# Hand-synchronised graph-attention layer: LN1 and Q/K/V projection, masked softmax attention with split float32r scores, then output projection, LN2, MLP and final LN

A Trainium2 kernel in raw Bass, reviewed for correctness before it was run.

## The reference

~~~python
import numpy as np
import jax
import jax.numpy as jnp
def _softmax(x, axis=-1):
    return jax.nn.softmax(x, axis=axis)
def _gelu(x):
    return jax.nn.gelu(x, approximate=True)
def _silu(x):
    return jax.nn.silu(x)
def _sigmoid(x):
    return jax.nn.sigmoid(x)
def _layernorm(x, axis=-1, eps=1e-05):
    m = jnp.mean(x, axis=axis, keepdims=True)
    v = jnp.var(x, axis=axis, keepdims=True)
    return (x - m) / jnp.sqrt(v + eps)
def _scatter_add(tgt, idx, src, axis=0):
    return tgt.at[idx].add(src)
def _segment_sum(src, seg, n):
    return jax.ops.segment_sum(src, seg, n)
kernel_name = 'mk_adj_resnorm_d1_adj_r2_8d99d3'
def setup_inputs(seed: int=0):
    np.random.seed(seed)
    _w = jnp.asarray
    def _rec_inputs():
        import jax
        import jax.numpy as jnp
        _gk = jax.random.key(seed)
        x = -0.0005207 + 1.001 * jax.random.normal(jax.random.fold_in(_gk, 1), (2048, 256), jnp.float32)
        _a = jax.random.bernoulli(jax.random.fold_in(_gk, 2), 0.00195312, (2048, 2048))
        adj = _a.astype(jnp.int32)
        _nm = jnp.ones((2048,), dtype=bool)
        nodemask = jnp.where(_nm, 1.0, 0.0).astype(jnp.int32)
        return (x, adj, nodemask)
    x, adj, nodemask = _rec_inputs()
    def _L0_gnn_setup():
        import jax, jax.numpy as jnp
        import numpy as np
        D = 256
        H = 8
        HD = D // H
        EPS = 1e-05
        NEG = -1e+30
        def layer_norm(x, scale, bias):
            mu = jnp.mean(x, axis=-1, keepdims=True)
            var = jnp.mean(jnp.square(x - mu), axis=-1, keepdims=True)
            return (x - mu) * jax.lax.rsqrt(var + EPS) * scale + bias
        key = jax.random.key(seed)
        ks = jax.random.split(key, 16)
        S = T = 2048
        inp = {'h_source': jax.random.normal(ks[0], (S, D), jnp.float32), 'h_target': jax.random.normal(ks[1], (T, D), jnp.float32), 'edge_mask': jax.random.randint(ks[2], (T, S), 0, 2, jnp.int32), 'source_mask': jnp.ones((S,), jnp.int32), 'target_mask': jnp.ones((T,), jnp.int32), 'ln1_scale': jnp.ones((D,), jnp.float32), 'ln1_bias': jnp.zeros((D,), jnp.float32), 'Wq': jax.random.normal(ks[3], (D, D), jnp.float32) / np.sqrt(D), 'bq': jnp.zeros((D,), jnp.float32), 'Wk': jax.random.normal(ks[4], (D, D), jnp.float32) / np.sqrt(D), 'bk': jnp.zeros((D,), jnp.float32), 'Wv': jax.random.normal(ks[5], (D, D), jnp.float32) / np.sqrt(D), 'bv': jnp.zeros((D,), jnp.float32), 'Wo': jax.random.normal(ks[6], (D, D), jnp.float32) / np.sqrt(D), 'bo': jnp.zeros((D,), jnp.float32), 'ln2_scale': jnp.ones((D,), jnp.float32), 'ln2_bias': jnp.zeros((D,), jnp.float32), 'W1': jax.random.normal(ks[7], (D, 4 * D), jnp.float32) / np.sqrt(D), 'W2': jax.random.normal(ks[8], (4 * D, D), jnp.float32) / np.sqrt(4 * D)}
        return inp
    _L0_gnn_all = _L0_gnn_setup()
    _L0_gnn_in = {k: v for k, v in _L0_gnn_all.items() if k in ('h_target', 'ln1_scale', 'ln1_bias', 'Wq', 'bq', 'Wk', 'bk', 'Wv', 'bv', 'Wo', 'bo', 'ln2_scale', 'ln2_bias', 'W1', 'W2')}
    del _L0_gnn_all
    return {'x': x, 'adj': adj, 'nodemask': nodemask, 'L0_gnn_h_target': _L0_gnn_in['h_target'], 'L0_gnn_ln1_scale': _L0_gnn_in['ln1_scale'], 'L0_gnn_ln1_bias': _L0_gnn_in['ln1_bias'], 'L0_gnn_Wq': _L0_gnn_in['Wq'], 'L0_gnn_bq': _L0_gnn_in['bq'], 'L0_gnn_Wk': _L0_gnn_in['Wk'], 'L0_gnn_bk': _L0_gnn_in['bk'], 'L0_gnn_Wv': _L0_gnn_in['Wv'], 'L0_gnn_bv': _L0_gnn_in['bv'], 'L0_gnn_Wo': _L0_gnn_in['Wo'], 'L0_gnn_bo': _L0_gnn_in['bo'], 'L0_gnn_ln2_scale': _L0_gnn_in['ln2_scale'], 'L0_gnn_ln2_bias': _L0_gnn_in['ln2_bias'], 'L0_gnn_W1': _L0_gnn_in['W1'], 'L0_gnn_W2': _L0_gnn_in['W2']}
def reference(x, adj, nodemask, L0_gnn_h_target, L0_gnn_ln1_scale, L0_gnn_ln1_bias, L0_gnn_Wq, L0_gnn_bq, L0_gnn_Wk, L0_gnn_bk, L0_gnn_Wv, L0_gnn_bv, L0_gnn_Wo, L0_gnn_bo, L0_gnn_ln2_scale, L0_gnn_ln2_bias, L0_gnn_W1, L0_gnn_W2):
    import jax
    import jax.numpy as jnp
    def _L0_gnn_ref(h_source, h_target, edge_mask, source_mask, target_mask, ln1_scale, ln1_bias, Wq, bq, Wk, bk, Wv, bv, Wo, bo, ln2_scale, ln2_bias, W1, W2):
        import jax, jax.numpy as jnp
        import numpy as np
        D = 256
        H = 8
        HD = D // H
        EPS = 1e-05
        NEG = -1e+30
        def layer_norm(x, scale, bias):
            mu = jnp.mean(x, axis=-1, keepdims=True)
            var = jnp.mean(jnp.square(x - mu), axis=-1, keepdims=True)
            return (x - mu) * jax.lax.rsqrt(var + EPS) * scale + bias
        smask = (source_mask == 1)[:, None]
        tmask = (target_mask == 1)[:, None]
        hs = layer_norm(h_source, ln1_scale, ln1_bias)
        ht = layer_norm(h_target, ln1_scale, ln1_bias)
        hs = jnp.where(smask, hs, 0.0)
        ht = jnp.where(tmask, ht, 0.0)
        T, S = (ht.shape[0], hs.shape[0])
        q = (ht @ Wq + bq).reshape(T, H, HD) / jnp.sqrt(jnp.float32(HD))
        k = (hs @ Wk + bk).reshape(S, H, HD)
        v = (hs @ Wv + bv).reshape(S, H, HD)
        logits = jnp.einsum('thd,shd->hts', q, k)
        logits = jnp.where(edge_mask[None] != 0, logits, NEG)
        probs = jax.nn.softmax(logits, axis=-1)
        ctx = jnp.einsum('hts,shd->thd', probs, v).reshape(T, D)
        attn = ctx @ Wo + bo
        attn = jnp.where(tmask, attn, 0.0)
        ht = ht + attn
        ht = layer_norm(ht, ln2_scale, ln2_bias)
        ht = jnp.where(tmask, ht, 0.0)
        ff = jax.nn.gelu(ht @ W1) @ W2
        return ht + ff
    x = _layernorm(x + _L0_gnn_ref(x, L0_gnn_h_target, adj, nodemask, nodemask, L0_gnn_ln1_scale, L0_gnn_ln1_bias, L0_gnn_Wq, L0_gnn_bq, L0_gnn_Wk, L0_gnn_bk, L0_gnn_Wv, L0_gnn_bv, L0_gnn_Wo, L0_gnn_bo, L0_gnn_ln2_scale, L0_gnn_ln2_bias, L0_gnn_W1, L0_gnn_W2), axis=-1)
    return x
_drawn_inputs = setup_inputs
def setup_inputs(seed=0):
    import zlib
    import numpy as np
    out = dict(_drawn_inputs(seed))
    spreads = {'L0_gnn_ln1_scale': (1.0, 0.2),
     'L0_gnn_ln1_bias': (0.0, 0.1),
     'L0_gnn_bq': (0.0, 0.415),
     'L0_gnn_bk': (0.0, 0.8),
     'L0_gnn_bv': (0.0, 0.1),
     'L0_gnn_bo': (0.0, 0.1),
     'L0_gnn_ln2_scale': (1.0, 0.2),
     'L0_gnn_ln2_bias': (0.0, 0.1)}
    factors = {}
    for name, (base, spread) in spreads.items():
        noise = np.random.default_rng([zlib.crc32(name.encode()), seed]).standard_normal(out[name].shape)
        drawn = base * np.exp(spread * noise) if base else spread * noise
        out[name] = jnp.asarray(drawn.astype(out[name].dtype))
    for name, factor in factors.items():
        out[name] = (out[name] * factor).astype(out[name].dtype)
    return out
~~~

## The kernel

A first version; none has passed the check yet.

The kernel computes the whole layer in three phases on five engines, with every dependency carried by an explicit semaphore. Phase one normalises 512-row chunks, projects Q, K and V, and stacks high and low float32r parts so that one 96-row matmul gives near-fp32 scores. Phase two pipelines 128 (tile, head) units through scoring, masking, exponential, transposing and weighting, with a ring of four logits buffers. Phase three reloads the context and normalised target rows from DRAM and finishes the layer in pairs of tiles, reusing the logits and probability buffers for weights and temporaries.

~~~python
from contextlib import ExitStack
import concourse.bass as bass
from concourse import mybir
ALU = mybir.AluOpType
ACT = mybir.ActivationFunctionType
AX = mybir.AxisListType
F32 = mybir.dt.float32
F32R = mybir.dt.float32r
BF16 = mybir.dt.bfloat16
I32 = mybir.dt.int32
P = 128
EPS = 1e-5
NEG = -1e30
LOWEST = -3.0e38
ds = bass.ds
def graph_attention(nc, x, adj, nodemask, h_target, ln1_scale, ln1_bias, Wq, bq, Wk, bk, Wv, bv, Wo, bo,
                    ln2_scale, ln2_bias, W1, W2, out):
    N, D = x.shape
    H = 8
    HD = D // H
    DF = W1.shape[1]
    TILES = N // P
    DK = D // P
    FK = DF // P
    CH = 512
    CT = CH // P
    CHUNKS = N // CH
    HALF = N // 2
    HPG = 4
    GROUPS = H // HPG
    QUARTERS = 4
    LR = 4
    Q_SCALE = 1.0 / float(HD) ** 0.5
    STACK = 3 * HD
    ctx = ExitStack()
    with ctx:
        def sb(name, shape, dt=F32):
            return ctx.enter_context(nc.sbuf_tensor(name, shape, dt))
        def sem(name):
            return ctx.enter_context(nc.semaphore(name))
        ht_dram = nc.dram_tensor("ht_scratch", (N, D), F32).ap()
        ctx_dram = nc.dram_tensor("ctx_scratch", (N, D), F32).ap()
        k_stack = sb("k_stack", [STACK, H, N], F32R)
        q_stack = sb("q_stack", [STACK, H, P], F32R)
        q_hi = sb("q_hi", [P, DK, N], F32R)
        q_lo = sb("q_lo", [P, DK, N], F32R)
        v_all = sb("v_all", [P, TILES, D])
        adj_sb = sb("adj_sb", [P, N], I32)
        mask_sb = sb("mask_sb", [P, N], BF16)
        ident = sb("ident", [P, P])
        node = sb("node", [P, TILES])
        node_i = sb("node_i", [P, TILES], I32)
        stats = sb("stats", [P, 2, CT, 6])
        moments = sb("moments", [P, 2, CT, 2])
        var_eps = sb("var_eps", [P, 2, CT])
        rstd = sb("rstd", [P, 2, CT])
        minus_half = sb("minus_half", [P, CT])
        rowmax = sb("rowmax", [P, H, 2])
        negmax = sb("negmax", [P, H])
        sums = sb("sums", [P, H])
        recip = sb("recip", [P, HPG])
        ctx_part = sb("ctx_part", [P, HPG * P])
        ctx_sum = sb("ctx_sum", [P, HPG, HD])
        ctx_norm = sb("ctx_norm", [P, D])
        logits = sb("logits", [P, LR, N])
        probs_t = sb("probs_t", [P, 2, TILES, P])
        k_hi = sb("k_hi", [P, DK, CH], F32R)
        k_lo = sb("k_lo", [P, DK, CH], F32R)
        h_tok = logits[:, 0, :].rearrange("p (s c d) -> p s c d", s=2, c=CT)
        h_feat = logits[:, 1, :].rearrange("p (s k n) -> p s k n", s=2, k=DK)
        raw = logits[:, 2, 0:2 * DK * CH].rearrange("p (s k n) -> p s k n", s=2, k=DK)
        wqkv = logits[:, 3, 0:3 * DK * D].rearrange("p (w k n) -> p w k n", w=3, k=DK)
        ln1_bc = logits[:, 3, 3 * DK * D:3 * DK * D + 2 * D].rearrange("p (w n) -> p w n", w=2)
        bv_bc = probs_t[:, 0, 0:2, :].rearrange("p a b -> p (a b)")
        bqk = probs_t[:, 0, 2, 0:2 * DK].rearrange("p (w k) -> p w k", w=2)
        w1_sb = logits[:, 0, :].rearrange("p (k n) -> p k n", k=DK)
        w2_sb = logits[:, 1, :].rearrange("p (k n) -> p k n", k=FK)
        wo_sb = logits[:, 2, 0:DK * D].rearrange("p (k n) -> p k n", k=DK)
        bo_bc = logits[:, 2, 2 * D:3 * D]
        scale2_bc = logits[:, 2, 3 * D:4 * D]
        bias2_bc = logits[:, 2, 4 * D:5 * D]
        gelu_t = probs_t[:, 0, 0:FK, :]
        ctx_t = probs_t[:, 0, FK:FK + DK, :]
        h2_t = probs_t[:, 0, FK + DK:FK + 2 * DK, :]
        in3 = logits[:, 3, 0:6 * D].rearrange("p (r w n) -> p r w n", r=2, w=3)
        h2 = logits[:, 3, 6 * D:8 * D].rearrange("p (r n) -> p r n", r=2)
        res = probs_t[:, 1, 0:2, :].rearrange("p a b -> p (a b)")
        res2 = probs_t[:, 1, 2:4, :].rearrange("p a b -> p (a b)")
        y_out = probs_t[:, 1, 4:8, :].rearrange("p (r a) b -> p r (a b)", r=2)
        bank = [ctx.enter_context(nc.psum_tensor(f"bank{i}", [P, CH], F32)) for i in range(4)]
        score = [ctx.enter_context(nc.psum_tensor(f"score{i}", [P, HALF], F32)) for i in range(2)]
        turned = bank[0:2]
        ctx_ps = bank[2]
        back_ps = bank[3]
        def dram_tiles(a):
            return a.rearrange("(c t p) d -> p c t d", p=P, t=CT)
        weights_loaded = sem("weights_loaded")
        x_loaded = [sem(f"x_loaded{s}") for s in range(2)]
        zeroed = sem("zeroed")
        ident_ready = sem("ident_ready")
        node_ready = sem("node_ready")
        half_ready = sem("half_ready")
        stat_step = sem("stat_step")
        var_ready = sem("var_ready")
        rstd_ready = sem("rstd_ready")
        norm_step = sem("norm_step")
        ln1_done = sem("ln1_done")
        ht_saved = sem("ht_saved")
        h_turned = sem("h_turned")
        h_copied = sem("h_copied")
        projected = sem("projected")
        v_projected = sem("v_projected")
        raw_ready = sem("raw_ready")
        hi_ready = sem("hi_ready")
        lo_ready = sem("lo_ready")
        v_stored = sem("v_stored")
        k_stacked = sem("k_stacked")
        adj_loaded = sem("adj_loaded")
        mask_ready = sem("mask_ready")
        q_stacked = [sem(f"q_stacked{g}") for g in range(GROUPS)]
        scores_ready = sem("scores_ready")
        masked = sem("masked")
        negmax_ready = sem("negmax_ready")
        probs_ready = sem("probs_ready")
        quarter_turned = sem("quarter_turned")
        copied_act = sem("copied_act")
        copied_dve = sem("copied_dve")
        ctx_done = sem("ctx_done")
        ctx_copied = sem("ctx_copied")
        ctx_back = sem("ctx_back")
        ctx_step = sem("ctx_step")
        ctx_ready = sem("ctx_ready")
        ctx_saved = sem("ctx_saved")
        lone_waits = {eng.engine: sem(f"lone_waits_{n}") for n, eng in (("sp", nc.sync), ("dve", nc.vector))}
        weights3_loaded = sem("weights3_loaded")
        rows_loaded = [sem(f"rows_loaded{r}") for r in range(2)]
        ctxt_turned = sem("ctxt_turned")
        ctxt_copied = sem("ctxt_copied")
        attn_ready = sem("attn_ready")
        ln2_step = sem("ln2_step")
        rstd2_ready = sem("rstd2_ready")
        rstd3_ready = sem("rstd3_ready")
        h2_turned = sem("h2_turned")
        h2_copied = sem("h2_copied")
        hidden_ready = sem("hidden_ready")
        gelu_ready = sem("gelu_ready")
        ff_ready = sem("ff_ready")
        ln3_step = sem("ln3_step")
        y_saved = [sem(f"y_saved{r}") for r in range(2)]
        block = ctx.enter_context(nc.Block())
        UNITS = TILES * H
        N_WEIGHTS = 9
        N_WEIGHTS3 = 6
        STACK_DMAS = 3 * HPG
        def wait_alone(eng, semaphore, value):
            eng.wait_ge(semaphore, value)
            eng.sem_inc(lone_waits[eng.engine], 1)
        @block.sync
        def _(sp):
            sp.dma_start(node_i[:, :], nodemask.rearrange("(t p) -> p t", p=P), allow_slow_non_contiguous=True).then_inc(weights_loaded, 16)
            sp.dma_start(ln1_bc[:, 0, :], ln1_scale.partition_broadcast(P)).then_inc(weights_loaded, 16)
            sp.dma_start(ln1_bc[:, 1, :], ln1_bias.partition_broadcast(P)).then_inc(weights_loaded, 16)
            def load_x(s, c):
                src = dram_tiles(x if s == 0 else h_target)
                sp.dma_start(h_tok[:, s, :, :], src[:, c, :, :]).then_inc(x_loaded[s], 16)
            load_x(0, 0)
            load_x(1, 0)
            for w, a in enumerate((Wk, Wv, Wq)):
                sp.dma_start(wqkv[:, w, :, :], a.rearrange("(k p) n -> p k n", p=P)).then_inc(weights_loaded, 16)
            sp.dma_start(bv_bc, bv.partition_broadcast(P)).then_inc(weights_loaded, 16)
            for w, a in enumerate((bk, bq)):
                sp.dma_start(bqk[:, w, :], a.rearrange("(k p) -> p k", p=P), allow_slow_non_contiguous=True).then_inc(weights_loaded, 16)
            sp.dma_start(adj_sb[:, :], adj[0:P, :]).then_inc(adj_loaded, 16)
            def prepare(c, last):
                wait_alone(sp, ln1_done, 2 * CT * c + 2 * CT)
                sp.dma_start(dram_tiles(ht_dram)[:, c, :, :], h_tok[:, 1, :, :]).then_inc(ht_saved, 16)
                if not last:
                    for s in range(2):
                        wait_alone(sp, h_turned, 2 * c + s + 1)
                        if s == 1:
                            wait_alone(sp, ht_saved, 16 * (c + 1))
                        load_x(s, c + 1)
                wait_alone(sp, lo_ready, 2 * c + 1)
                for g, part in enumerate((k_hi, k_lo, k_hi)):
                    for q in range(HPG):
                        dst = k_stack[HD * g:HD * (g + 1), :, ds(c * CH, CH)].rearrange(
                            "p (k q) n -> p q k n", q=HPG)[:, q, :, :]
                        sp.dma_start(dst.bitcast(F32), part[HD * q:HD * (q + 1), :, :].bitcast(F32)).then_inc(k_stacked, 16)
            with sp.Fori(0, CHUNKS - 1) as c:
                prepare(c, False)
            prepare(CHUNKS - 1, True)
            def stack_q(t, g):
                for r, part in enumerate((q_hi, q_hi, q_lo)):
                    for q in range(HPG):
                        sp.dma_start(q_stack[HD * r:HD * (r + 1), g * HPG + q, :].bitcast(F32),
                                     part[HD * q:HD * (q + 1), g, ds(t * P, P)].bitcast(F32)).then_inc(q_stacked[g], 16)
            sp.wait_ge(lo_ready, 2 * CHUNKS)
            for g in range(GROUPS):
                stack_q(0, g)
            def attend(t, last):
                if not last:
                    wait_alone(sp, mask_ready, t + 1)
                    sp.dma_start(adj_sb[:, :], adj[ds((t + 1) * P, P), :]).then_inc(adj_loaded, 16)
                    for g in range(GROUPS):
                        wait_alone(sp, scores_ready, 2 * (t * H + HPG * (g + 1)))
                        stack_q(t + 1, g)
                wait_alone(sp, ctx_ready, GROUPS * (t + 1))
                sp.dma_start(ctx_dram[ds(t * P, P), :], ctx_norm[:, :]).then_inc(ctx_saved, 16)
            with sp.Fori(0, TILES - 1) as t:
                attend(t, False)
            sp.wait_ge(quarter_turned, QUARTERS * UNITS)
            sp.dma_start(w1_sb, W1.rearrange("(k p) n -> p k n", p=P)).then_inc(weights3_loaded, 16)
            sp.dma_start(w2_sb, W2.rearrange("(k p) n -> p k n", p=P)).then_inc(weights3_loaded, 16)
            sp.dma_start(wo_sb, Wo.rearrange("(k p) n -> p k n", p=P)).then_inc(weights3_loaded, 16)
            for dst, a in ((bo_bc, bo), (scale2_bc, ln2_scale), (bias2_bc, ln2_bias)):
                sp.dma_start(dst, a.partition_broadcast(P)).then_inc(weights3_loaded, 16)
            attend(TILES - 1, True)
            sp.wait_ge(ctx_saved, 16 * TILES)
            sp.wait_ge(ht_saved, 16 * CHUNKS)
            def load_rows(t, r):
                for w, a in enumerate((ctx_dram, ht_dram, x)):
                    sp.dma_start(in3[:, r, w, :], a[ds(t * P, P), :]).then_inc(rows_loaded[r], 16)
            def save_rows(t, r):
                wait_alone(sp, ln3_step, 6 * t + 6)
                sp.dma_start(out[ds(t * P, P), :], y_out[:, r, :]).then_inc(y_saved[r], 16)
            load_rows(0, 0)
            load_rows(1, 1)
            def finish(i, last):
                for r in range(2):
                    save_rows(2 * i + r, r)
                    if not last:
                        load_rows(2 * i + 2 + r, r)
            with sp.Fori(0, TILES // 2 - 1) as i:
                finish(i, False)
            finish(TILES // 2 - 1, True)
            for r in range(2):
                sp.wait_ge(y_saved[r], 16 * (TILES // 2))
        @block.gpsimd
        def _(pool):
            pool.memset(ident[:, :], 0.0).then_inc(zeroed, 1)
            pool.wait_ge(zeroed, 1)
            pool.affine_select(out=ident[:, :], in_=ident[:, :], compare_op=ALU.not_equal, fill=1.0, base=0,
                               pattern=[[-1, P]], channel_multiplier=1).then_inc(ident_ready, 1)
            pool.memset(minus_half[:, :], -0.5).then_inc(half_ready, 1)
            pool.wait_ge(half_ready, 1)
            def rsqrt1(c):
                for s in range(2):
                    pool.wait_ge(var_ready, 2 * c + s + 1)
                    pool.tensor_tensor(rstd[:, s, :], var_eps[:, s, :], minus_half[:, :], ALU.pow).then_inc(rstd_ready, 1)
            with pool.Fori(0, CHUNKS) as c:
                rsqrt1(c)
            def rsqrt2(t):
                pool.wait_ge(ln2_step, 8 * t + 5)
                pool.tensor_tensor(rstd[:, 0, 0:1], var_eps[:, 0, 0:1], minus_half[:, 0:1], ALU.pow).then_inc(rstd2_ready, 1)
            def rsqrt3(t):
                pool.wait_ge(ln3_step, 6 * t + 5)
                pool.tensor_tensor(rstd[:, 1, 0:1], var_eps[:, 1, 0:1], minus_half[:, 0:1], ALU.pow).then_inc(rstd3_ready, 1)
            rsqrt2(0)
            with pool.Fori(0, TILES - 1) as t:
                rsqrt2(t + 1)
                rsqrt3(t)
            rsqrt3(TILES - 1)
        @block.tensor
        def _(pe):
            pe.wait_ge(ident_ready, 1)
            pe.wait_ge(weights_loaded, 16 * N_WEIGHTS)
            def turn_chunk(c, s):
                pe.wait_ge(ln1_done, 2 * CT * c + CT * (s + 1))
                if s == 1 or not isinstance(c, int) or c > 0:
                    pe.wait_ge(h_copied, 2 * (2 * c + s))
                for k in range(DK):
                    for t in range(CT):
                        mm = pe.transpose(bank[k][:, t * P:(t + 1) * P], h_tok[:, s, t, k * P:(k + 1) * P],
                                          ident[:, :])
                mm.then_inc(h_turned, 1)
            def project_t(c, s, w):
                pe.wait_ge(h_copied, 2 * (2 * c + s + 1))
                if s == 1 or not isinstance(c, int) or c > 0:
                    pe.wait_ge(raw_ready, 2 * c + s)
                for m in range(DK):
                    for k in range(DK):
                        mm = pe.matmul(bank[2 + m][:, :], wqkv[:, w, k, m * P:(m + 1) * P], h_feat[:, s, k, :],
                                       start=(k == 0), stop=(k == DK - 1))
                mm.then_inc(projected, 1)
            def project_v(c):
                if not isinstance(c, int) or c > 0:
                    pe.wait_ge(v_stored, c)
                for t in range(CT):
                    for k in range(DK):
                        mm = pe.matmul(score[0][:, t * D:(t + 1) * D], h_feat[:, 0, k, t * P:(t + 1) * P],
                                       wqkv[:, 1, k, :], start=(k == 0), stop=(k == DK - 1))
                mm.then_inc(v_projected, 1)
            def prepare(c):
                turn_chunk(c, 0)
                project_t(c, 0, 0)
                turn_chunk(c, 1)
                project_v(c)
                project_t(c, 1, 2)
            prepare(0)
            with pe.Fori(1, CHUNKS) as c:
                prepare(c)
            pe.wait_ge(k_stacked, 16 * STACK_DMAS * CHUNKS)
            pe.wait_ge(v_stored, CHUNKS)
            pe.wait_ge(raw_ready, 2 * CHUNKS)
            pe.wait_ge(h_copied, 4 * CHUNKS)
            def score_half(t, h, half, first):
                if half == 0 and h % HPG == 0:
                    pe.wait_ge(q_stacked[h // HPG], 16 * STACK_DMAS * (t + 1))
                if not first:
                    pe.wait_ge(masked, 2 * (t * H + h) - 1 + half)
                for n in range(HALF // CH):
                    col = half * HALF + n * CH
                    mm = pe.matmul(score[half][:, n * CH:(n + 1) * CH], q_stack[:, h, :],
                                   k_stack[:, h, col:col + CH], start=True, stop=True)
                mm.then_inc(scores_ready, 1)
            def turn_quarter(t, h, q, first):
                u = t * H + h
                if q == 0:
                    pe.wait_ge(probs_ready, u + 1)
                if not (first and q < 2):
                    pe.wait_ge(copied_act if q % 2 == 0 else copied_dve, 2 * u + q // 2)
                for i in range(4):
                    b = 4 * q + i
                    mm = pe.transpose(turned[q % 2][:, i * P:(i + 1) * P], logits[:, h % LR, b * P:(b + 1) * P],
                                      ident[:, :])
                mm.then_inc(quarter_turned, 1)
            def weigh_half(t, h, half, first_tile):
                u = t * H + h
                if half == 0:
                    pe.wait_ge(copied_act, 2 * u + 2)
                    pe.wait_ge(copied_dve, 2 * u + 2)
                    if h % HPG == 0 and not (first_tile and h == 0):
                        pe.wait_ge(ctx_copied, GROUPS * t + h // HPG)
                for k in range(2 * half, 2 * half + 2):
                    for j in range(HPG):
                        s = HPG * k + j
                        mm = pe.matmul(ctx_ps[HD * j:HD * (j + 1), (h % HPG) * P:(h % HPG + 1) * P],
                                       v_all[:, s, h * HD:(h + 1) * HD], probs_t[:, h % 2, s, :],
                                       start=(k == 0), stop=(k == TILES // HPG - 1), skip_group_check=True)
                if half == 1:
                    mm.then_inc(ctx_done, 1)
            def turn_back(n, first):
                pe.wait_ge(ctx_copied, n + 1)
                if not first:
                    pe.wait_ge(ctx_step, 2 * n - 1)
                for i in range(HPG):
                    mm = pe.transpose(back_ps[:, i * P:(i + 1) * P], ctx_part[:, i * P:(i + 1) * P], ident[:, :])
                mm.then_inc(ctx_back, 1)
            def attend(t):
                first = isinstance(t, int) and t == 0
                last = isinstance(t, int) and t == TILES - 1
                for h in range(H):
                    hs, ts = (h + 3) % H, t + (h + 3) // H
                    hw, tw = (h - 1) % H, t + (h - 1) // H
                    more = not (last and h + 3 >= H)
                    before = not (first and h == 0)
                    turn_quarter(t, h, 0, first and h == 0)
                    if before:
                        weigh_half(tw, hw, 0, first)
                    turn_quarter(t, h, 1, first and h == 0)
                    if more:
                        score_half(ts, hs, 0, False)
                    turn_quarter(t, h, 2, first and h == 0)
                    if before:
                        weigh_half(tw, hw, 1, first)
                    turn_quarter(t, h, 3, first and h == 0)
                    if more:
                        score_half(ts, hs, 1, False)
                    if h == 5:
                        turn_back(GROUPS * t, first)
                    if h == 1 and not first:
                        turn_back(GROUPS * t - 1, False)
            for h in range(3):
                for half in range(2):
                    score_half(0, h, half, h == 0)
            attend(0)
            with pe.Fori(1, TILES - 1) as t:
                attend(t)
            attend(TILES - 1)
            weigh_half(TILES - 1, H - 1, 0, False)
            weigh_half(TILES - 1, H - 1, 1, False)
            turn_back(GROUPS * TILES - 1, False)
            pe.wait_ge(weights3_loaded, 16 * N_WEIGHTS3)
            def out_project(t, r, n, first):
                pe.wait_ge(rows_loaded[r], 48 * n)
                if first:
                    pe.wait_ge(copied_dve, 2 * UNITS)
                    pe.wait_ge(copied_act, 2 * UNITS)
                else:
                    pe.wait_ge(ctxt_copied, t)
                for k in range(DK):
                    mm = pe.transpose(turned[0][:, k * P:(k + 1) * P], in3[:, r, 0, k * P:(k + 1) * P], ident[:, :])
                mm.then_inc(ctxt_turned, 1)
                if not first:
                    pe.wait_ge(ln2_step, 8 * t - 7)
                pe.wait_ge(ctxt_copied, t + 1)
                for k in range(DK):
                    mm = pe.matmul(turned[1][:, 0:D], ctx_t[:, k, :], wo_sb[:, k, :], start=(k == 0), stop=(k == DK - 1))
                mm.then_inc(attn_ready, 1)
            def turn_h2(t, r, first):
                pe.wait_ge(ln2_step, 8 * t + 8)
                if first:
                    pe.wait_ge(ctx_copied, GROUPS * TILES)
                else:
                    pe.wait_ge(h2_copied, t)
                for k in range(DK):
                    mm = pe.transpose(ctx_ps[:, k * P:(k + 1) * P], h2[:, r, k * P:(k + 1) * P], ident[:, :])
                mm.then_inc(h2_turned, 1)
            def mlp_in(t):
                pe.wait_ge(h2_copied, t + 1)
                if isinstance(t, int) and t == 0:
                    pe.wait_ge(masked, 2 * UNITS)
                else:
                    pe.wait_ge(gelu_ready, 2 * t)
                for f in range(FK):
                    for k in range(DK):
                        mm = pe.matmul(score[0][:, f * P:(f + 1) * P], w1_sb[:, k, f * P:(f + 1) * P], h2_t[:, k, :],
                                       start=(k == 0), stop=(k == DK - 1))
                    if f % 4 == 3:
                        mm.then_inc(hidden_ready, 1)
            def mlp_out(t):
                pe.wait_ge(gelu_ready, 2 * t + 2)
                if isinstance(t, int) and t == 0:
                    pe.wait_ge(ctx_ready, GROUPS * TILES)
                else:
                    pe.wait_ge(ln3_step, 6 * t - 5)
                for f in range(FK):
                    mm = pe.matmul(back_ps[:, 0:D], gelu_t[:, f, :], w2_sb[:, f, :], start=(f == 0), stop=(f == FK - 1))
                mm.then_inc(ff_ready, 1)
            out_project(0, 0, 1, True)
            turn_h2(0, 0, True)
            def finish(i, last):
                for r in range(2):
                    t = 2 * i + r
                    mlp_in(t)
                    more = not (last and r == 1)
                    if more:
                        out_project(t + 1, 1 - r, i + 1 + r, False)
                    mlp_out(t)
                    if more:
                        turn_h2(t + 1, 1 - r, False)
            finish(0, False)
            with pe.Fori(1, TILES // 2 - 1) as i:
                finish(i, False)
            finish(TILES // 2 - 1, True)
        @block.scalar
        def _(act):
            def copy_chunk(c, s):
                act.wait_ge(h_turned, 2 * c + s + 1)
                if not isinstance(c, int) or c > 0:
                    act.wait_ge(projected, 2 * (c - 1) + s + 1)
                    if s == 0:
                        act.wait_ge(v_projected, c)
                for k in range(DK):
                    act.copy(h_feat[:, s, k, :], bank[k][:, :]).then_inc(h_copied, 1)
            def hi_part(c, s):
                act.wait_ge(raw_ready, 2 * c + s + 1)
                if s == 0:
                    if not isinstance(c, int) or c > 0:
                        act.wait_ge(k_stacked, 16 * STACK_DMAS * c)
                    act.copy(k_hi[:, :, :], raw[:, s, :, :]).then_inc(hi_ready, 1)
                else:
                    act.copy(q_hi[:, :, ds(c * CH, CH)], raw[:, s, :, :]).then_inc(hi_ready, 1)
            def prepare(c):
                copy_chunk(c, 0)
                copy_chunk(c, 1)
                hi_part(c, 0)
                hi_part(c, 1)
            prepare(0)
            with act.Fori(1, CHUNKS) as c:
                prepare(c)
            def exponential(t, h, first):
                act.wait_ge(negmax_ready, t * H + h + 1)
                if not first and h % HPG == 0:
                    act.wait_ge(ctx_ready, GROUPS * (t - 1) + h // HPG + 1)
                act.activation(logits[:, h % LR, :], logits[:, h % LR, :], ACT.Exp, bias=negmax[:, h:h + 1], scale=1.0,
                               accum_out=sums[:, h:h + 1]).then_inc(probs_ready, 1)
            def copy_quarter(t, h, q, free):
                u = t * H + h
                act.wait_ge(quarter_turned, QUARTERS * u + q + 1)
                if q == 0 and not free:
                    act.wait_ge(ctx_done, u - 1)
                act.copy(probs_t[:, h % 2, 4 * q:4 * q + 4, :].rearrange("p a b -> p (a b)"),
                         turned[q % 2][:, :]).then_inc(copied_act, 1)
            def copy_ctx(n, units, first):
                act.wait_ge(ctx_done, units)
                if not first:
                    act.wait_ge(ctx_back, n)
                act.copy(ctx_part[:, :], ctx_ps[:, :]).then_inc(ctx_copied, 1)
            def attend(t):
                first = isinstance(t, int) and t == 0
                last = isinstance(t, int) and t == TILES - 1
                for h in range(H):
                    copy_quarter(t, h, 0, first and h < 2)
                    if not (last and h + 1 == H):
                        exponential(t + (h + 1) // H, (h + 1) % H, first and h + 1 < H)
                    copy_quarter(t, h, 2, True)
                    if h == 4:
                        copy_ctx(GROUPS * t, t * H + HPG, first)
                    if h == 0 and not first:
                        copy_ctx(GROUPS * t - 1, t * H, False)
            exponential(0, 0, True)
            attend(0)
            with act.Fori(1, TILES - 1) as t:
                attend(t)
            attend(TILES - 1)
            copy_ctx(GROUPS * TILES - 1, UNITS, False)
            def copy_ctxt(t, first):
                act.wait_ge(ctxt_turned, t + 1)
                if not first:
                    act.wait_ge(attn_ready, t)
                else:
                    act.wait_ge(ctx_done, UNITS)
                act.copy(ctx_t, turned[0][:, 0:D].rearrange("p (k n) -> p k n", k=DK)).then_inc(ctxt_copied, 1)
            def copy_h2(t, first):
                act.wait_ge(h2_turned, t + 1)
                if not first:
                    act.wait_ge(hidden_ready, 2 * t)
                act.copy(h2_t, ctx_ps[:, 0:D].rearrange("p (k n) -> p k n", k=DK)).then_inc(h2_copied, 1)
            def gelu(t, half, first):
                act.wait_ge(hidden_ready, 2 * t + half + 1)
                if not first:
                    act.wait_ge(ff_ready, t)
                act.activation(gelu_t[:, 4 * half:4 * half + 4, :].rearrange("p a b -> p (a b)"),
                               score[0][:, half * CH:(half + 1) * CH], ACT.Gelu_apprx_tanh).then_inc(gelu_ready, 1)
            copy_ctxt(0, True)
            copy_h2(0, True)
            def finish(t, first, last):
                gelu(t, 0, first)
                gelu(t, 1, first)
                if not last:
                    copy_ctxt(t + 1, False)
                    copy_h2(t + 1, False)
            finish(0, True, False)
            with act.Fori(1, TILES - 1) as t:
                finish(t, False, False)
            finish(TILES - 1, False, True)
        @block.vector
        def _(dve):
            dve.wait_ge(weights_loaded, 16 * N_WEIGHTS)
            dve.tensor_scalar(node[:, :], node_i[:, :], 1.0, None, ALU.is_equal).then_inc(node_ready, 1)
            dve.wait_ge(node_ready, 1)
            def ln1_stats(c, s):
                base = 2 * CT * (2 * c + s)
                dve.wait_ge(x_loaded[s], 16 * (c + 1))
                for i in range(CT):
                    dve.bn_stats(stats[:, s, i, :], h_tok[:, s, i, :]).then_inc(stat_step, 1)
                wait_alone(dve, stat_step, base + CT)
                for i in range(CT):
                    dve.bn_aggr(moments[:, s, i, :], stats[:, s, i, :]).then_inc(stat_step, 1)
                dve.wait_ge(stat_step, base + 2 * CT)
                dve.tensor_scalar(var_eps[:, s, :], moments[:, s, :, 1], EPS, None, ALU.add).then_inc(var_ready, 1)
            def ln1_apply(c, s):
                base = 2 * CT * (2 * c + s)
                dve.wait_ge(rstd_ready, 2 * c + s + 1)
                for i in range(CT):
                    row = h_tok[:, s, i, :]
                    dve.tensor_scalar(row, row, moments[:, s, i, 0:1], rstd[:, s, i:i + 1], ALU.subtract,
                                      ALU.mult).then_inc(norm_step, 1)
                dve.wait_ge(norm_step, base + CT)
                for i in range(CT):
                    row = h_tok[:, s, i, :]
                    dve.scalar_tensor_tensor(out=row, in0=row, scalar=node[:, ds(c * CT + i, 1)], in1=ln1_bc[:, 0, :],
                                             op0=ALU.mult, op1=ALU.mult).then_inc(norm_step, 1)
                dve.wait_ge(norm_step, base + 2 * CT)
                for i in range(CT):
                    row = h_tok[:, s, i, :]
                    dve.scalar_tensor_tensor(out=row, in0=ln1_bc[:, 1, :], scalar=node[:, ds(c * CT + i, 1)], in1=row,
                                             op0=ALU.mult, op1=ALU.add).then_inc(ln1_done, 1)
            def add_bias(c, s):
                dve.wait_ge(projected, 2 * c + s + 1)
                if not isinstance(c, int) or c > 0:
                    dve.wait_ge(lo_ready, 2 * (c - 1) + s + 1)
                for m in range(DK):
                    if s == 0:
                        last = dve.tensor_scalar(raw[:, s, m, :], bank[2 + m][:, :], bqk[:, 0, m:m + 1], None, ALU.add)
                    else:
                        last = dve.tensor_scalar(raw[:, s, m, :], bank[2 + m][:, :], bqk[:, 1, m:m + 1], Q_SCALE, ALU.add,
                                                 ALU.mult)
                last.then_inc(raw_ready, 1)
            def lo_part(c, s):
                dve.wait_ge(hi_ready, 2 * c + s + 1)
                if s == 0:
                    if not isinstance(c, int) or c > 0:
                        dve.wait_ge(k_stacked, 16 * STACK_DMAS * c)
                    hi, lo = k_hi[:, :, :], k_lo[:, :, :]
                else:
                    hi, lo = q_hi[:, :, ds(c * CH, CH)], q_lo[:, :, ds(c * CH, CH)]
                dve.tensor_tensor(lo, raw[:, s, :, :], hi.bitcast(F32), ALU.subtract).then_inc(lo_ready, 1)
            def store_v(c):
                dve.wait_ge(v_projected, c + 1)
                for i in range(CT):
                    last = dve.tensor_tensor(v_all[:, ds(c * CT + i, 1), :].rearrange("p a d -> p (a d)"),
                                             score[0][:, i * D:(i + 1) * D], bv_bc, ALU.add)
                last.then_inc(v_stored, 1)
            def prepare(c):
                add_bias(c, 0)
                lo_part(c, 0)
                store_v(c)
                add_bias(c, 1)
                lo_part(c, 1)
            def ln1(c):
                ln1_stats(c, 0)
                ln1_stats(c, 1)
                ln1_apply(c, 0)
                ln1_apply(c, 1)
            ln1(0)
            prepare(0)
            with dve.Fori(1, CHUNKS) as c:
                ln1(c)
                prepare(c)
            def make_mask(t, first):
                dve.wait_ge(adj_loaded, 16 * (t + 1))
                if not first:
                    dve.wait_ge(masked, 2 * t * H)
                dve.tensor_scalar(mask_sb[:, :], adj_sb[:, :], 0.0, NEG, ALU.is_equal, ALU.mult).then_inc(mask_ready, 1)
                dve.wait_ge(mask_ready, t + 1)
            def mask_half(t, h, half, free):
                u = t * H + h
                if half == 0 and not free:
                    dve.wait_ge(quarter_turned, QUARTERS * (u - LR + 1))
                if half == 1:
                    dve.wait_ge(masked, 2 * u + 1)
                wait_alone(dve, scores_ready, 2 * u + half + 1)
                start = LOWEST if half == 0 else rowmax[:, h, 0:1]
                dve.tensor_tensor_reduce(logits[:, h % LR, half * HALF:(half + 1) * HALF], score[half][:, :],
                                         mask_sb[:, half * HALF:(half + 1) * HALF], 1.0, start, ALU.add, ALU.max,
                                         rowmax[:, h, half:half + 1]).then_inc(masked, 1)
            def negate(t, h):
                dve.wait_ge(masked, 2 * (t * H + h) + 2)
                dve.tensor_scalar(negmax[:, h:h + 1], rowmax[:, h, 1:2], -1.0, None, ALU.mult).then_inc(negmax_ready, 1)
            def copy_quarter(t, h, q, free):
                u = t * H + h
                dve.wait_ge(quarter_turned, QUARTERS * u + q + 1)
                if q == 1 and not free:
                    dve.wait_ge(ctx_done, u - 1)
                dve.tensor_copy(probs_t[:, h % 2, 4 * q:4 * q + 4, :].rearrange("p a b -> p (a b)"),
                                turned[q % 2][:, :]).then_inc(copied_dve, 1)
            def normalise(n, g, saved):
                if saved is not None:
                    dve.wait_ge(ctx_saved, saved)
                dve.wait_ge(ctx_back, n + 1)
                dve.tensor_reduce(ctx_sum[:, :, :], back_ps[:, :].rearrange("p (h j d) -> p h d j", h=HPG, j=HPG), AX.X,
                                  ALU.add).then_inc(ctx_step, 1)
                dve.reciprocal(recip[:, :], sums[:, g * HPG:(g + 1) * HPG]).then_inc(ctx_step, 1)
                dve.wait_ge(ctx_step, 2 * n + 2)
                for i in range(HPG):
                    last = dve.tensor_scalar(ctx_norm[:, (g * HPG + i) * HD:(g * HPG + i + 1) * HD], ctx_sum[:, i, :],
                                             recip[:, i:i + 1], None, ALU.mult)
                last.then_inc(ctx_ready, 1)
            def attend(t):
                first = isinstance(t, int) and t == 0
                last = isinstance(t, int) and t == TILES - 1
                for h in range(H):
                    hm, tm = (h + 2) % H, t + (h + 2) // H
                    more = not (last and h + 2 >= H)
                    free = first and h + 2 < LR
                    if more:
                        if hm == 0:
                            make_mask(tm, False)
                        mask_half(tm, hm, 0, free)
                    copy_quarter(t, h, 1, first and h < 2)
                    if more:
                        mask_half(tm, hm, 1, free)
                        negate(tm, hm)
                    copy_quarter(t, h, 3, True)
                    if h == 5:
                        normalise(GROUPS * t, 0, None if first else 16 * t)
                    if h == 1 and not first:
                        normalise(GROUPS * t - 1, 1, None)
            make_mask(0, True)
            for h in range(2):
                for half in range(2):
                    mask_half(0, h, half, True)
                negate(0, h)
            attend(0)
            with dve.Fori(1, TILES - 1) as t:
                attend(t)
            attend(TILES - 1)
            normalise(GROUPS * TILES - 1, 1, None)
            dve.wait_ge(weights3_loaded, 16 * N_WEIGHTS3)
            def row_stats(src, slot, step, base):
                dve.wait_ge(step, base)
                dve.bn_stats(stats[:, slot, 0, :], src).then_inc(step, 1)
                wait_alone(dve, step, base + 1)
                dve.bn_aggr(moments[:, slot, 0, :], stats[:, slot, 0, :]).then_inc(step, 1)
                dve.wait_ge(step, base + 2)
                dve.tensor_scalar(var_eps[:, slot, 0:1], moments[:, slot, 0, 1:2], EPS, None, ALU.add).then_inc(step, 1)
            def ln2(t, r, n, first):
                base = 8 * t
                m = node[:, ds(t, 1)]
                dve.wait_ge(attn_ready, t + 1)
                dve.wait_ge(rows_loaded[r], 48 * n)
                if first:
                    dve.wait_ge(ctx_done, UNITS)
                dve.tensor_tensor(res, turned[1][:, 0:D], bo_bc, ALU.add).then_inc(ln2_step, 1)
                dve.wait_ge(ln2_step, base + 1)
                dve.scalar_tensor_tensor(out=res, in0=res, scalar=m, in1=in3[:, r, 1, :], op0=ALU.mult,
                                         op1=ALU.add).then_inc(ln2_step, 1)
                row_stats(res, 0, ln2_step, base + 2)
                dve.wait_ge(rstd2_ready, t + 1)
                dve.tensor_scalar(res, res, moments[:, 0, 0, 0:1], rstd[:, 0, 0:1], ALU.subtract,
                                  ALU.mult).then_inc(ln2_step, 1)
                dve.wait_ge(ln2_step, base + 6)
                dve.scalar_tensor_tensor(out=res, in0=res, scalar=m, in1=scale2_bc, op0=ALU.mult,
                                         op1=ALU.mult).then_inc(ln2_step, 1)
                dve.wait_ge(ln2_step, base + 7)
                dve.scalar_tensor_tensor(out=h2[:, r, :], in0=bias2_bc, scalar=m, in1=res, op0=ALU.mult,
                                         op1=ALU.add).then_inc(ln2_step, 1)
            def ln3(t, r, n):
                base = 6 * t
                dve.wait_ge(ff_ready, t + 1)
                if not (isinstance(t, int) and t == 0):
                    dve.wait_ge(ln3_step, base)
                dve.tensor_tensor(res2, back_ps[:, 0:D], h2[:, r, :], ALU.add).then_inc(ln3_step, 1)
                dve.wait_ge(ln3_step, base + 1)
                dve.tensor_tensor(res2, res2, in3[:, r, 2, :], ALU.add).then_inc(ln3_step, 1)
                row_stats(res2, 1, ln3_step, base + 2)
                dve.wait_ge(rstd3_ready, t + 1)
                if n is not None:
                    dve.wait_ge(y_saved[r], 16 * n)
                dve.tensor_scalar(y_out[:, r, :], res2, moments[:, 1, 0, 0:1], rstd[:, 1, 0:1], ALU.subtract,
                                  ALU.mult).then_inc(ln3_step, 1)
            ln2(0, 0, 1, True)
            def finish(i, last):
                first = isinstance(i, int) and i == 0
                for r in range(2):
                    t = 2 * i + r
                    if not (last and r == 1):
                        ln2(t + 1, 1 - r, i + 1 + r, False)
                    ln3(t, r, None if first else i)
            finish(0, False)
            with dve.Fori(1, TILES // 2 - 1) as i:
                finish(i, False)
            finish(TILES // 2 - 1, True)
_INS = ["x", "adj", "nodemask", "L0_gnn_h_target", "L0_gnn_ln1_scale", "L0_gnn_ln1_bias", "L0_gnn_Wq", "L0_gnn_bq",
        "L0_gnn_Wk", "L0_gnn_bk", "L0_gnn_Wv", "L0_gnn_bv", "L0_gnn_Wo", "L0_gnn_bo", "L0_gnn_ln2_scale",
        "L0_gnn_ln2_bias", "L0_gnn_W1", "L0_gnn_W2"]
def kernel(**inputs):
    import numpy as _np
    import concourse.bacc as _bacc
    from concourse import mybir as _mybir
    from concourse.bass_utils import run_bass_kernel_spmd as _run
    nc = _bacc.Bacc("TRN2", target_bir_lowering=False, num_devices=1)
    arrays, args = {}, []
    for name in _INS:
        a = _np.ascontiguousarray(inputs[name])
        arrays[f"in_{name}_dram"] = a
        args.append(nc.dram_tensor(f"in_{name}_dram", a.shape, _mybir.dt.from_np(a.dtype), kind="ExternalInput").ap())
    shape = inputs["x"].shape
    args.append(nc.dram_tensor("out_0_dram", shape, _mybir.dt.float32, kind="ExternalOutput").ap())
    graph_attention(nc, *args)
    r = _run(nc, [arrays], core_ids=[0])
    return r.results[0]["out_0_dram"]
~~~

## The check

The check is the build for the chip, then a run in the instruction-level simulator with its race detector on. The run must end, and the outputs must be finite and agree with the reference within bounds. The ways it can end:

A. it passes
B. a data race: two accesses to the same memory (SBUF, PSUM or DRAM) that nothing orders, a PSUM bank conflict among them
C. a semaphore race: a wait that different increments can meet, or an increment or clear that is not ordered with a wait and can change what the wait sees
D. deadlock or hang: instructions wait on each other for ever, whether the build finds the cycle, the simulator stops, or the run times out
E. NaN or inf turns up in an output or on the way
F. wrong values: finite, but they differ from the reference by more than the check allows
G. a read of memory that was never written or still holds another tile's data, or an access out of bounds
H. the build refuses the kernel: no space, an operand or instruction that the hardware rules do not allow, or a check of the builder such as low-precision accumulation
I. the chip stops the program with an error

## The review, before the run

**Space.** SBUF comes to about 188 KiB per partition, of which `k_stack` takes 64, `logits` 32 and `q_hi` plus `q_lo` 32. PSUM is four single banks and two double ones, exactly eight.

**Phase one counts.**
- `stat_step` and `norm_step` gain 8 per (c, s), matching `base = 2 * CT * (2 * c + s)`.
- `h_copied` gains 2 per (c, s) and ends at 16, which PE waits for.
- `k_stacked` gains 192 per chunk. `k_hi` and `k_lo` are rewritten only after `16 * STACK_DMAS * c`.
- `weights_loaded` has nine DMAs and is waited on only at its total.

**Phase two, with u = 8t + h.**
- Score banks: PE waits `masked` at 2u-1+half, the previous unit's same half.
- Logits ring: `quarter_turned` at 4(u-3) frees slot u-4.
- `turned` banks: copy counts 2u + q//2 match alternate quarters.
- `probs_t`: `ctx_done` at u-1 covers unit u-2.
- `ctx_ps`, `ctx_part`, `back_ps`, `sums` and `ctx_norm` are each guarded by the previous reader's count.
- The four accumulation groups in `ctx_ps` occupy different quadrants. A later head's start clears bits, not finished data.
- No wait cycle appears. PE runs three units ahead on scores, DVE two on masks and ACT one on exponentials.

**Phase three.** `ln2_step` gains 8 and `ln3_step` 6 per tile. PE's 8t-7 and 6t-5, Pool's 8t+5 and 6t+5, and SP's 6t+6 land on the right instructions. `rows_loaded` counts 48n per slot. `quarter_turned` at 512 precedes the weight loads over `logits`.

**Numerics.** Rows without edges become a uniform -1e30, so exp gives 1 everywhere, as in the reference. The hi/lo products pair correctly, and Q is scaled after its bias. Every byte that is read appears to be written first.

**Least trusted: the change of use of `logits[:, 0, :]` between phases one and two.** `h_tok` covers that slot, and `h_tok[:, 1]` is columns 1024 to 2047. SP stores it with `sp.dma_start(dram_tiles(ht_dram)[:, c, :, :], h_tok[:, 1, :, :]).then_inc(ht_saved, 16)`.

For chunks 0 to 2, `wait_alone(sp, ht_saved, 16 * (c + 1))` protects the reload. That wait sits under `if not last`, so chunk 3's store has no such wait. The next wait for it is `sp.wait_ge(ht_saved, 16 * CHUNKS)`, after the whole attention phase.

Meanwhile `mask_half(0, 0, 1, True)` writes `logits[:, 0, 1024:2048]`, the same bytes. It has no `quarter_turned` wait, which leaves `masked` at 1 and `scores_ready` at 2. Behind `scores_ready`, PE waited for `k_stacked` 768, `v_stored` 4, `raw_ready` 8, `h_copied` 16 and `q_stacked[0]` 192. None includes the fourth `ht_saved` increment. The DVE write and the DMA's read are therefore unordered by any semaphore.

What might save it is that the `k_stack` DMAs were issued later from the same SP queue and are waited on. The Trainium skill's "DMA: Bandwidth & Descriptors" says completion is not FIFO per issuing engine, though an earlier descriptor on one SDMA engine has finished reading when a later one completes. Both shapes use 16 engines, so silicon probably returns correct data. A detector that follows semaphores would still report the pair.

**Smaller doubts.** `k_stack` and `q_stack` are float32r tensors filled through `.bitcast(F32)` DMAs, which a build rule on float32r producers might refuse. Pool `pow` and the `tensor_tensor_reduce` operand forms are also taken on trust. The same-engine reuse of `ctx_sum` in the last `normalise` is ordered through `copied_dve`, PE, ACT and `ctx_back`.

Chances: A 24%, B 54%, C 2%, D 2%, E 2%, F 4%, G 2%, H 9%, I 1%.

Forecast: B

## The result

The version passed the check.

## Why

The version passed. There is no earlier try and no run with a part left out, so the explanation below comes from the code and the skill pages.

**Chunk 3's store against the first mask writes.** This is the least obvious place. SP stores `h_tok[:, 1, :, :]` into `ht_dram`, and those bytes are `logits[:, 0, 1024:2048]`. DVE overwrites them in `mask_half(0, 0, 1, True)`. No wait on the fourth `ht_saved` increment stands between the two, but another chain does.

After the store, SP issues chunk 3's twelve `k_stack` DMAs on the same queue. PE then passes `pe.wait_ge(k_stacked, 16 * STACK_DMAS * CHUNKS)`, which is 768, before any score. DVE waits for `scores_ready`, and 768 needs every increment of all 48 DMAs.

The store's slowest dimension is 128 on both sides and a `k_stack` DMA's is 32, so by the skill's DMA page each runs on all 16 engines. That page says a completion increment lands only after every earlier write from its engine, and that an earlier descriptor has by then finished reading. The store is therefore done before the first score. Had all twelve of these `k_stack` DMAs run on fewer engines, that proof would be lost. Whether the detector credits this rule or does not compare the pair is not settled.

**Other views laid over `logits` and `probs_t`.** PE's four waits before scoring (`k_stacked`, `v_stored`, `raw_ready`, `h_copied`) close most phase-one uses. The last read of `raw` lies behind `lo_ready`, which SP awaits before `stack_q(0, g)`. The reload for phase three is held by `sp.wait_ge(quarter_turned, QUARTERS * UNITS)`, 512, the last transpose out of `logits`. Unit 127 sits in slot 3, which these loads do not touch, so a count two units lower, 504, is what would let `Wo` and the three broadcast rows land in slot 2 while unit 126 might still be awaiting transposition.

**Score banks.** For unit 1, `2 * (t * H + h) - 1 + half` asks for 1 and then 2, the two masked halves of unit 0. A value one lower would allow PE to overwrite a half still being read.

**The logits ring.** Unit 4 waits for `quarter_turned` 4, all four quarters of unit 0, whose slot it takes. Units 0 to 3 are `free`, rightly, because no attention unit held the slot before.

**`ctx_ps`.** Four accumulation groups are open at once in one bank, but `ctx_ps[HD * j:HD * (j + 1), ...]` puts each in its own 32-partition quadrant. Between a head's two halves no other matmul starts a group there. Placing the four groups in columns of one quadrant, with `start` on each, would have lost partial sums.

**DMA counts.** `q_stacked[g]` gains 192 per tile, and the next batch is issued only after that group's scores. `rows_loaded[r]` gains 48 per batch and is refilled only after `ln3_step` 6t+6. A wait is thus never filled by a later batch.

**Numerics.** K is stacked as high, low, high and Q as high, high, low, so only low times low is dropped. In a row without edges, adding about -1e30 absorbs every score. All logits are then equal and exp gives 1, matching the reference's uniform row. The bf16 rounding of the mask value does no harm.

The pass also shows that the build took the `.bitcast(F32)` fills and Pool's `ALU.pow`.

## On a chip

A run on a chip is not run. The order between chunk 3's store and the first mask writes rests on the DMA page's account of 16-engine transfers, not on a wait for the store itself. Nothing shown measures how exact the float32r products, the table-based Gelu, or Pool's `pow` are on silicon.

## The review in hindsight

The forecast was B and the kernel passed. The step that went wrong reads: "The DVE write and the DMA's read are therefore unordered by any semaphore." Just before it the review lists `k_stacked` 768 among the waits behind `scores_ready`, and just after it notes that the later `k_stack` DMAs share the SP queue and that both shapes use 16 engines. Those facts supply the order.

The review leaned on the sentence that completion is not FIFO per issuing engine. That page illustrates it with a later DMA on one engine, which says nothing of the other fifteen. With both transfers on all 16 engines, the same passage gives the reverse: each increment lands after that engine's earlier writes.

The review then assumed, without evidence, that "A detector that follows semaphores would still report the pair." No detector behaviour was shown. Carrying the list through from the store, to the `k_stack` DMAs, to 768, to `scores_ready`, would have closed the suspicion about the bytes from the code and the page, though not the question of what a detector reports.

The space sum, semaphore counts, ring distances and accumulation-group reasoning agree with the pass.

## What to carry to other kernels

When a buffer changes use while a DMA may still be reading it, look for any completed wait that implies that DMA, not only a wait on its own semaphore. On the SP or ACT queue, a later DMA on the same queue, waited for in full, can cover an earlier one only if it uses every engine the earlier one used, so work out the engine count of both from their slowest dimensions. Where the later DMA misses any of those engines, or the queues differ, do not rely on it: wait on the earlier DMA's own semaphore.
